# A change to a kernel

A Trainium2 kernel in raw Bass. Each change is traced through the code before it is run; then its result is given, and at the end why.

## The inputs

From the reference program:

~~~python
kernel_name = 'mk_gnn_ffn_d2_gnn_r32_990f7c'
~~~

The reference program's inputs, by name, type and shape:

~~~text
x: float32 [3125, 256]
src: int32 [53125]
dst: int32 [53125]
edge_weight: float32 [53125]
L0_gnn_W1: float32 [256, 1024]
L0_gnn_b1: float32 [1024]
L0_gnn_gamma: float32 [1024]
L0_gnn_beta: float32 [1024]
L0_gnn_W2: float32 [1024, 256]
L0_gnn_b2: float32 [256]
L0_ffn_router_w: float32 [8, 256]
L0_ffn_w1: float32 [8, 256, 256]
L0_ffn_b1: float32 [8, 256]
L0_ffn_w2: float32 [8, 256, 256]
L0_ffn_b2: float32 [8, 256]
L1_gnn_W: float32 [256, 512]
L1_gnn_b: float32 [256]
L1_ffn_gate_w: float32 [256, 16]
L1_ffn_gate_b: float32 [16]
L1_ffn_w1: float32 [16, 256, 512]
L1_ffn_b1: float32 [16, 512]
L1_ffn_w2: float32 [16, 512, 256]
L1_ffn_b2: float32 [16, 256]
L1_ffn_gamma: float32 [256]
L1_ffn_beta: float32 [256]
~~~

## The kernel

This version passes the check below. Parts that the changes do not touch are left out, as marked.

~~~python
import concourse.bass as bass
from concourse import mybir
from contextlib import ExitStack
fp32 = mybir.dt.float32
fp16 = mybir.dt.float16
i32 = mybir.dt.int32
u32 = mybir.dt.uint32
ALU = mybir.AluOpType
ACT = mybir.ActivationFunctionType
AX = mybir.AxisListType
ds = bass.ds
N = 3125
D = 256
NE = 53125
P = 125
T = N // P
# ... lines 17 to 23 left out
ROUNDS = -(-NE // WIN)
NE_PAD = 25 * WIN
NE_LEN = NE_PAD + ROUNDS * WIN
NO_NODE = 1 << 20
REGION = -(-N // 128) * 128 + 128
# ... lines 29 to 34 stand in the diff
PROJECT = ((0, 1, 2, 3), (4, 5, 6, 7), (8, 9, 10, 11), (12, 13, 14, 15), (16, 17, 18, 19), (20, 21, 22), (23, 24))
GROUP_TILES = 8
PARTS_OF_BLOCK = (0, 4, 8, 12, 16, 19, 22, T)
class Programs:
    def sync(self, body):
# ... lines 40 to 55 left out
def gnn_moe(nc, x, src, dst, edge_weight, L0_gnn_W1, L0_gnn_b1, L0_gnn_gamma, L0_gnn_beta, L0_gnn_W2,
# ... lines 57 to 63 left out
    with ctx:
# ... lines 65 to 69 left out
        def sem(name):
            s = nc.alloc_semaphore(f"{name}_{stage[0]}_{part[0]}")
            stage_sems.append(s)
            return s
# ... lines 74 to 87 left out
        ewl_dram = dram("ewl_dram", [128, NSUB])
        rowl_dram = dram("rowl_dram", [128, NSUB + 1], fp16)
        coll_dram = dram("coll_dram", [128, NSUB + 1], fp16)
# ... lines 91 to 94 left out
        tok_t = sb("tok", [P, T, D + 2])
        tok = tok_t[:, :, 0:D]
        arena = sb("arena", [128, 32768])
        work = sb("work", [128, 4104])
        def view(t, at, dims, parts=128, half=False):
            size = 1
            for d in dims:
                size *= d
            flat = t[0:parts, at:at + size // 2].bitcast(fp16) if half else t[0:parts, at:at + size]
            names = "abcd"[:len(dims)]
            if len(dims) == 1:
                return flat
            return flat.rearrange(f"p ({' '.join(names)}) -> p {' '.join(names)}",
                                  **{n: d for n, d in zip(names, dims)})
# ... lines 109 to 112 left out
        rows16 = view(arena, ROWS, [KS, 2 * D + 2], half=True)
        masks16 = view(arena, ROWS + KS * (D + 1), [9, P + 1], half=True)[:, :, 0:P]
        MASKS = ROWS + 12 * (D + 1)
        edge_masks = view(arena, MASKS, [6, P + 1], half=True)[:, :, 0:P]
        MATRIX = MASKS + 6 * (P + 1) // 2
        adjacency = [view(arena, MATRIX + i * T * (P + 1) // 2, [T, P + 1], P, half=True)[:, :, 0:P] for i in range(2)]
        LISTS = MATRIX + T * (P + 1)
        row_list = view(arena, LISTS, [NSUB + 1], half=True)[:, 0:NSUB]
        col_list = view(arena, LISTS + (NSUB + 1) // 2, [NSUB + 1], half=True)[:, 0:NSUB]
        HOTS = LISTS + NSUB + 1
        col_hot = [view(arena, HOTS + i * 2 * (P + 1), [4, P + 1], half=True)[:, :, 0:P] for i in range(2)]
        assert HOTS + 4 * (P + 1) <= 32768
        x16 = xres_t[:, :, :].bitcast(fp16)
        x3 = view(arena, 16384, [T, D], P)
        w1g = view(work, 0, [DC, HID])
        list_ew = view(work, 3048, [NSUB])
# ... lines 129 to 137 left out
        before = sb("before", [P, P])
        node_row = sb("node_row", [128, P])
        node_base = sb("node_base", [128, T])
        expert_row = sb("expert_row", [128, 16])
        region_row = sb("region_row", [128, 16])
        nibble_row = sb("nibble_row", [1, MOST_TILES])
        zero_rows = sb("zero_rows", [128, D + 2])
# ... lines 145 to 150 stand in the diff
        pad_i = view(arena, 5120, [179], 25).bitcast(i32)
        pad_z = view(arena, 5376, [179], 25)
        shared = sb("shared", [128, 4 * D])
        meta_src = view(shared, 0, [U, KS]).bitcast(i32)
        meta_dst = view(shared, U * KS, [U, KS]).bitcast(i32)
# ... lines 156 to 189 left out
        psum = [ctx.enter_context(nc.psum_tensor(f"bank{i}", [128, 512], fp32)) for i in range(8)]
        s_x = [sem(f"s_x{b}") for b in range(T // U)]; s_w = sem("s_w"); s_const = sem("s_const"); s_pad = sem("s_pad")
        s_dst = sem("s_dst"); s_src = sem("s_src"); s_ew = sem("s_ew"); s_tr = sem("s_tr"); s_dve = sem("s_dve")
        s_wg = sem("s_wg"); s_next = sem("s_next"); s_dstb = sem("s_dstb")
        s_st = sem("s_st"); s_var = sem("s_var"); s_sq = sem("s_sq"); s_n = sem("s_n"); s_xn = sem("s_xn")
# ... lines 195 to 201 stand in the diff
                n[0] += 1
                ins.then_inc(s, 1)
                eng.wait_ge(s, n[0])
            link.count = n
            return link
        EC = NE // P
        dst_a = view(arena, 2048, [EC], P).bitcast(i32)
        dst_b = view(arena, 2560, [EC], P).bitcast(i32)
        dst_f = view(arena, 3072, [EC], P)
# ... lines 211 to 213 left out
        sub_f = view(arena, 9216, [EC], P)
        blk_f = view(arena, 9728, [EC], P)
        rel16 = view(arena, 10240, [EC + 1], P, half=True)[:, 0:EC]
        hits16 = view(arena, 10496, [SPAN, EC + 1], P, half=True)[:, :, 0:EC]
        past16 = view(arena, 12672, [SPAN, NSUB + 1], P, half=True)
        rec = view(arena, 16896, [EC, 3], P)
        ew_a = view(arena, 18176, [EC], P)
        lists = view(arena, 18688, [T // U, 128 * 3], P)
# ... lines 222 to 228 stand in the diff
        span_count = view(arena, 23440, [SPAN], P)
        unsorted = view(arena, 23456, [1], P)
        first_i = view(arena, 23464, [T // U], P).bitcast(i32)
        ones16 = view(arena, 23472, [2], P, half=True)
        rec_tail = view(arena, 23480, [3])
        BIG = float(3 << 22)
        setup = Programs()
        @setup.sync
        def _(sp):
            sp.dma_start(dst_a, dst.rearrange("(p c) -> p c", p=P)).then_inc(s_dst, 16)
# ... lines 239 to 247 left out
            sp.wait_ge(s_const, 4)
# ... lines 249 to 251 left out
            sp.dma_start(tail(ew_pad), pad_z[:, :]).then_inc(s_pad, 16)
            sp.dma_start(rec_dram[NE:NE + 128, :], rec_tail).then_inc(s_recd, 16)
            sp.wait_ge(s_rec, 1)
            sp.wait_ge(s_recew, 1)
# ... lines 256 to 262 stand in the diff
        @setup.scalar
        def _(act):
            act.wait_ge(s_next, 1)
            act.dma_start(dst_b[0:P - 1, :], dst[1:1 + (P - 1) * EC].rearrange("(p c) -> p c", p=P - 1)).then_inc(s_dstb, 16)
            act.dma_start(dst_b[P - 1:P, 0:EC - 1], dst[1 + (P - 1) * EC:NE].rearrange("(p c) -> p c", p=1)).then_inc(s_dstb, 16)
            act.dma_start(vec_rows[0:HC, :], L0_gnn_b1.rearrange("(m p) -> m p", p=128)).then_inc(s_w, 16)
            act.dma_start(vec_rows[HC:2 * HC, :], L0_gnn_gamma.rearrange("(m p) -> m p", p=128)).then_inc(s_w, 16)
            act.dma_start(vec_rows[2 * HC:3 * HC, :], L0_gnn_beta.rearrange("(m p) -> m p", p=128)).then_inc(s_w, 16)
            act.dma_start(vec_rows[EB0:EB1, :], L0_ffn_b1.rearrange("e (c p) -> (e c) p", p=128)).then_inc(s_w, 16)
            act.dma_start(vec_rows[EB1:VROWS, :], L1_ffn_b1.rearrange("e (c p) -> (e c) p", p=128)).then_inc(s_w, 16)
            act.dma_start(router[:, :], L0_ffn_router_w).then_inc(s_w, 16)
            act.dma_start(w1g, L0_gnn_W1.rearrange("(c p) h -> p c h", p=128)).then_inc(s_wg, 16)
# ... lines 275 to 280 stand in the diff
                act.wait_ge(s_var, (b + 1) * U)
                nc.scalar.activation(mean_v[:, b * U:(b + 1) * U], mv[:, b * U:(b + 1) * U, 1], ACT.Sqrt,
                                     bias=eps[0:P, :]).then_inc(s_sq, 1)
                if b:
                    for t in range((b - 1) * U, b * U):
                        act.wait_ge(s_n, t + 1)
                        nc.scalar.copy(x16[:, t, 0:D], tok[:, t, :]).then_inc(s_hi, 1)
            for t in range(T - U, T):
                act.wait_ge(s_n, t + 1)
                nc.scalar.copy(x16[:, t, 0:D], tok[:, t, :]).then_inc(s_hi, 1)
            for n in range(T // U):
                act.wait_ge(s_lt, n + 1)
                act.wait_ge(s_lcopy, n + 1)
                nc.scalar.copy(list_ew[:, n * P:(n + 1) * P], psum[n][:, 2 * P:3 * P]).then_inc(s_lew, 1)
            act.wait_ge(s_wg, 16 * 4)
        @setup.gpsimd
        def _(pool):
            pool.memset(dst_b, NO_NODE).then_inc(s_next, 1)
            pool.memset(pad_i[:, :], NO_NODE).then_inc(s_const, 1)
# ... lines 300 to 306 stand in the diff
            pool.iota(iota_sub, [[1, NSUB + 1]], base=0, channel_multiplier=0,
                      allow_small_or_imprecise_dtypes=True).then_inc(s_const, 1)
            pool.memset(ident[:, :], 0.0).then_inc(s_const, 1)
            pool.memset(ones[:, :], 1.0).then_inc(s_const, 1)
            pool.memset(eps[:, :], LN_EPS).then_inc(s_const, 1)
# ... lines 312 to 318 stand in the diff
                      allow_small_or_imprecise_dtypes=True).then_inc(s_const, 1)
            pool.iota(node_row[:, :], [[1, P]], base=0, channel_multiplier=0,
                      allow_small_or_imprecise_dtypes=True).then_inc(s_const, 1)
            pool.iota(node_base[:, :], [[P, T]], base=0, channel_multiplier=0,
                      allow_small_or_imprecise_dtypes=True).then_inc(s_const, 1)
            pool.iota(region_row[:, :], [[REGION, 16]], base=0, channel_multiplier=0,
                      allow_small_or_imprecise_dtypes=True).then_inc(s_const, 1)
            pool.iota(tile_start[:, :], [[128, MOST_TILES]], base=0, channel_multiplier=0,
                      allow_small_or_imprecise_dtypes=True).then_inc(s_const, 1)
            pool.memset(degree[:, :], 0.0).then_inc(s_const, 1)
            pool.iota(tok_t[:, :, D], [[2 * P, T]], base=0, channel_multiplier=2,
                      allow_small_or_imprecise_dtypes=True)
            for k in range(4):
                pool.memset(nibble_row.rearrange("p (n k) -> p n k", k=4)[:, :, k], float(16 ** k)).then_inc(s_const, 1)
            pool.wait_ge(s_const, 13)
            pool.affine_select(out=before[:, :], in_=before[:, :], compare_op=ALU.is_gt, fill=0.0,
                               base=0, pattern=[[1, P]], channel_multiplier=-1).then_inc(s_const, 1)
            def low_parts(b):
                pool.wait_ge(s_x[b], 32)
                pool.wait_ge(s_n, (b + 1) * U)
                pool.memset(x16[:, b * U:(b + 1) * U, 2 * D:2 * D + 1], 1.0).then_inc(s_lo_one, 1)
                for t in range(b * U, (b + 1) * U):
                    pool.wait_ge(s_hi, t + 1)
# ... lines 342 to 354 stand in the diff
            pe.wait_ge(s_const, 11)
            pe.wait_ge(s_w, 16 * 6)
            nc.tensor.transpose(psum[7][:, 0:VROWS], vec_rows[:, :], ident[0:VROWS, 0:VROWS])
            for c in range(DC):
                last = nc.tensor.transpose(psum[6][:, c * E0:(c + 1) * E0], router[:, c * 128:(c + 1) * 128], ident[0:E0, 0:E0])
            last.then_inc(s_tr, 1)
            for lo, hi, bank in ((0, 500, 4), (500, NSUB + 1, 5)):
                for k in range(SPAN):
                    if bank == 4:
                        pe.wait_ge(s_spread, k + 1)
                    last = nc.tensor.matmul(psum[bank][0:1, 0:hi - lo], ones16[0:P, 0:1], past16[:, k, lo:hi],
# ... lines 366 to 377 left out
                for f in range(3):
                    last = nc.tensor.transpose(psum[b][:, f * P:(f + 1) * P], listed[0:P, b, :, f], ident[0:P, 0:P])
                last.then_inc(s_lt, 1)
        @setup.vector
        def _(dve):
# ... lines 383 to 390 stand in the diff
            link.count[0] += 1
            link(nc.vector.tensor_scalar(rel16, sub_f, sub_f[:, 0:1], None, ALU.subtract))
            for k in range(SPAN):
                nc.vector.tensor_scalar(hits16[:, k, :], rel16, float(k), 0.0, ALU.is_equal, ALU.add,
                                        accum_out=span_count[:, k:k + 1]).then_inc(s_dve, 1)
                link.count[0] += 1
            for k in range(SPAN):
                dve.wait_ge(s_dve, link.count[0] - SPAN + k + 1)
                nc.vector.tensor_scalar(past16[:, k, :], iota_sub, span_at[:, k:k + 1], span_count[:, k:k + 1],
                                        ALU.is_gt, ALU.mult).then_inc(s_spread, 1)
            dve.wait_ge(s_src, 16)
            link(nc.vector.tensor_copy(src_f, src_a))
            link(nc.vector.tensor_scalar(blk_f, src_f, 1.0 / P, -(P // 2) / P, ALU.mult, ALU.add))
# ... lines 404 to 411 stand in the diff
            dve.sem_inc(s_table, 1)
            dve.wait_ge(s_counts, 2)
            nc.vector.tensor_copy(first_i, psum[4][0:P, 0:T // U]).then_inc(s_col, 1)
            dve.wait_ge(s_dstb, 32)
            link(nc.vector.tensor_copy(later[:, 0, :], dst_b))
            link(nc.vector.tensor_copy(later[:, 1, :], dst_a))
            link(nc.vector.tensor_tensor(later[:, 1, :], later[:, 0, :], later[:, 1, :], ALU.is_lt))
            nc.vector.tensor_reduce(unsorted, later[:, 1, :], AX.X, ALU.add).then_inc(s_first, 1)
            link(nc.vector.tensor_tensor(gaps[:, 0:NSUB], table[:, 1:NSUB + 1], table[:, 0:NSUB], ALU.subtract))
            link(nc.vector.tensor_reduce(scal[:, 2:3], gaps[:, 0:NSUB], AX.X, ALU.max))
            link(nc.vector.tensor_scalar(scal[:, 2:3], scal[:, 2:3], 128.0, None, ALU.is_gt))
            link(nc.vector.tensor_tensor(gaps[:, NSUB:NSUB + T], table[:, SUBS:NSUB + 1:SUBS], table[:, 0:NSUB:SUBS], ALU.subtract))
            link(nc.vector.tensor_reduce(scal[:, 0:1], gaps[:, NSUB:NSUB + T], AX.X, ALU.max))
            link(nc.vector.tensor_scalar(scal[:, 0:1], scal[:, 0:1], float(WIN), None, ALU.is_gt))
# ... lines 426 to 429 left out
            link(nc.vector.tensor_scalar(scal[:, 1:2], table[:, NSUB:NSUB + 1], float(NE), None, ALU.is_lt))
            link(nc.vector.tensor_tensor(scal[:, 2:3], scal[:, 2:3], scal[:, 1:2], ALU.max))
            link(nc.vector.tensor_scalar(rounds[:, 0:1], scal[:, 2:3], float(ROUNDS - 1), 1.0, ALU.mult, ALU.add))
            link(nc.vector.tensor_scalar(scal[:, 3:4], scal[:, 2:3], -1.0, 1.0, ALU.mult, ALU.add))
            link(nc.vector.tensor_copy(rounds[:, 1:2], scal[:, 3:4]))
            link(nc.vector.tensor_scalar(rounds[:, 2:3], scal[:, 2:3], float(ROUNDS), None, ALU.mult))
            link(nc.vector.tensor_scalar(starts[:, 0:T], table[:, 0:NSUB:SUBS], scal[:, 3:4], None, ALU.mult))
            dve.sem_inc(s_ready, 1)
# ... lines 438 to 444 left out
            def normalise(b):
                dve.wait_ge(s_sq, b + 1)
                nc.vector.reciprocal(rstd[:, b * U:(b + 1) * U], mean_v[:, b * U:(b + 1) * U]).then_inc(s_rs, 1)
                dve.wait_ge(s_rs, b + 1)
                for t in range(b * U, (b + 1) * U):
                    nc.vector.tensor_scalar(tok[:, t, :], xres[:, t, :], mv[:, t, 0:1], rstd[:, t:t + 1],
# ... lines 451 to 466 stand in the diff
            for n in range(T // U):
                lists_of(n)
        def first_graph_dense(s_evac):
            DW = [t for t in range(T) if t % U not in (1, 3)]
# ... lines 471 to 475 left out
            CUT = PARTS_OF_BLOCK
# ... lines 477 to 504 left out
            def when_dense(eng, body):
                eng.wait_ge(s_ready, 1)
# ... lines 507 to 510 left out
            def _(sp):
                def body():
                    for k in range(NG):
                        if k >= 3:
                            sp.wait_ge(s_used, (k - 2) * KG)
                        elif k == 2:
                            sp.wait_ge(s_lew, T // U)
                            sp.wait_ge(s_lcopy, T // U)
                            sp.wait_ge(s_lcol, T // U)
                            sp.dma_start(ewl_dram, list_ew).then_inc(s_saved, 16)
                            sp.dma_start(rowl_dram[:, 0:NSUB], row_list).then_inc(s_saved, 16)
                            sp.dma_start(coll_dram[:, 0:NSUB], col_list).then_inc(s_saved, 16)
# ... lines 523 to 545 left out
            def _(dve):
                def masks(n):
                    k, q = divmod(n, KG)
                    if q == 0:
                        dve.wait_ge(s_meta[k % 3], 32 * (k // 3 + 1))
                        nc.vector.tensor_scalar(win_local[:, k % 3, :], win_dst[:, k % 3, :], float(GW[k] * P), None,
                                                ALU.subtract).then_inc(s_local, 1)
# ... lines 553 to 555 left out
                    nc.vector.tensor_tensor(
                        edge_masks[:, n % 2 * GROUP:(n % 2 + 1) * GROUP, :], iota16[:, 0:P].unsqueeze(1).broadcast_to([128, GROUP, P]),
                        win_local[:, k % 3, GROUP * q:GROUP * (q + 1)].unsqueeze(2).broadcast_to([128, GROUP, P]),
                        ALU.is_equal).then_inc(s_mask, 1)
                def hots(b):
                    j, i = divmod(b, PARTS)
                    lo, hi = DW[j] * SUBS + CUT[i], DW[j] * SUBS + CUT[i + 1]
                    if b >= 2:
# ... lines 564 to 570 stand in the diff
                        j = DW.index(t)
                        dve.wait_ge(s_dense, j + 1)
                        if j:
                            dve.wait_ge(s_turn, order.index(DW[j - 1]) + 1)
                        acc = psum[j % 2]
                        nc.vector.tensor_copy(degree[:, t:t + 1], acc[0:P, D:D + 1])
                        nc.vector.tensor_tensor(win_sum[:, 0, :], acc[0:P, 0:D], tok[:, t, :], ALU.add).then_inc(s_dsum, 1)
                    else:
# ... lines 579 to 584 left out
                        nc.vector.tensor_tensor(win_sum[:, 1, :], acc[0:P, 0:D], tok[:, t, :], ALU.add).then_inc(s_gsum, 1)
# ... lines 586 to 605 left out
                        statistics(g, m)
                    add(GW[NG - 1])
                    add(DW[ND - 1])
                    for g, m in products(ND, 2):
                        statistics(g, m)
# ... lines 611 to 616 stand in the diff
            @dense.tensor
            def _(pe):
                def gathered(n):
                    k, q = divmod(n, KG)
                    if q == 0 and k:
# ... lines 622 to 630 left out
                def build(b):
# ... lines 632 to 634 left out
                    for n in range(CUT[b % PARTS + 1] - CUT[b % PARTS]):
                        last = nc.tensor.matmul(psum[6 + b % 2][:, n * P:(n + 1) * P], row_hot[b % 2][:, n, :], col_hot[b % 2][:, n, :],
                                                start=True, stop=True)
                    last.then_inc(s_tile, 1)
                def multiply(j, i):
# ... lines 640 to 643 left out
                    for k in range(CUT[i], CUT[i + 1]):
                        nc.tensor.matmul(psum[j % 2][0:P, 0:D + 1], adjacency[j % 2][:, k, :], x16[:, k, D:2 * D + 1],
                                         start=(k == 0), stop=False)
                        last = nc.tensor.matmul(psum[j % 2][0:P, 0:D], adjacency[j % 2][:, k, :], x16[:, k, 0:D],
# ... lines 648 to 686 left out
                        turn(t)
                    for g, m in products(ND, 2):
                        project(g, m)
                pe.wait_ge(s_vec, 2)
# ... lines 691 to 699 stand in the diff
            @dense.scalar
            def _(act):
                def evacuate(b):
                    j, i = divmod(b, PARTS)
# ... lines 704 to 707 left out
                    nc.scalar.copy(adjacency[j % 2][:, :, SUB * CUT[i]:SUB * CUT[i + 1]].rearrange("p b (k d) -> p b k d", d=SUB),
                                   psum[6 + b % 2][0:P, 0:n * P].rearrange("p (k b d) -> p b k d", k=n, d=SUB)).then_inc(s_evac, 1)
# ... lines 710 to 740 left out
                act.wait_ge(s_vec, 2)
                when_dense(act, body)
            return dense
        def first_graph_general(s_evac, built):
# ... lines 745 to 795 left out
            def _(dve):
                dve.sem_inc(s_sum, 1)
                dve.sem_inc(s_post, 1)
                def body(r, b, rb):
                    def masks(w, q):
                        x = rb * U + w
                        if q == 0:
                            dve.wait_ge(s_meta[w], (rb + 1) * 32)
                            nc.vector.tensor_scalar(dst_local[:, w, :], meta_dst[:, w, :], node_base[:, ds(b * U + w, 1)], None,
                                                    ALU.subtract).then_inc(s_local, 1)
                            dve.wait_ge(s_local, x + 1)
                        dve.wait_ge(s_used, FREE + x * KG + q - RING + 1)
                        for j in range(q * GROUP, (q + 1) * GROUP):
                            m = nc.vector.tensor_scalar(masks16[:, j % (RING * GROUP), :], iota16[:, 0:P],
                                                        dst_local[:, w, j:j + 1], None, ALU.is_equal)
                        m.then_inc(s_mask, 1)
                    def add(w):
# ... lines 813 to 818 left out
                        nc.vector.tensor_tensor(summed[:, w % 2, 0:D], acc[0:P, 0:D], tok[:, ds(b * U + w, 1), :],
# ... lines 820 to 822 left out
                    def bias(w):
                        g = rb * U + w
                        for q in range(2):
                            dve.wait_ge(s_proj, 2 * g + q + 1)
                            nc.vector.tensor_tensor(
                                h1T[:, 4 * q:4 * q + 4, ds((b * U + w) * P, P)],
                                psum[4 + q][:, 0:4 * P].rearrange("p (m n) -> p m n", m=4),
                                b1g[:, 4 * q:4 * q + 4].unsqueeze(2).broadcast_to([128, 4, P]), ALU.add).then_inc(s_post, 1)
# ... lines 831 to 886 left out
            def _(act):
                act.sem_inc(s_kept, 1)
                def body(r, b, rb):
                    for w in range(U):
                        g = rb * U + w
                        act.wait_ge(s_sum, 1 + (g + 1) * 2)
                        nc.scalar.copy(tok[:, ds(b * U + w, 1), :], summed[:, w % 2:w % 2 + 1, 0:D]).then_inc(s_kept, 1)
# ... lines 894 to 897 left out
        def second_graph_dense():
            DW = [t for t in range(T) if t % U in (1, 3)]
# ... lines 900 to 905 left out
            CUT = PARTS_OF_BLOCK
# ... lines 907 to 918 left out
            rows_of = view(arena, 8274, [NSUB + 1], half=True)[:, 0:NSUB]
            cols_16 = view(arena, 8590, [NSUB + 1], half=True)[:, 0:NSUB]
            cols_of = view(arena, 8906, [NSUB])
            ew_of = view(arena, 9532, [NSUB])
# ... lines 923 to 930 left out
            s_local = sem("s_local"); s_mask = sem("s_mask"); s_used = sem("s_used"); s_lists = sem("s_lists"); s_cols = sem("s_cols")
# ... lines 932 to 968 left out
            def _(dve):
                def masks(n):
                    k, q = divmod(n, KG)
                    if q == 0:
                        dve.wait_ge(s_meta[k % 3], 48 * (k // 3 + 1))
                        nc.vector.tensor_scalar(win_local[:, k % 3, :], win_dst[:, k % 3, :], float(GW[k] * P), None,
                                                ALU.subtract).then_inc(s_local, 1)
# ... lines 976 to 978 left out
                    for j in range(GROUP * q, GROUP * q + GROUP):
                        last = nc.vector.tensor_scalar(edge_w[:, n % MASKS_AHEAD * GROUP + j % GROUP, :], node_row[:, :],
                                                       win_local[:, k % 3, j:j + 1], win_ew[:, k % 3, j:j + 1], ALU.is_equal, ALU.mult)
                    last.then_inc(s_mask, 1)
                def hots(b):
                    j, i = divmod(b, PARTS)
                    lo, hi = DW[j] * SUBS + CUT[i], DW[j] * SUBS + CUT[i + 1]
                    if b >= 2:
                        dve.wait_ge(s_tile, b - 1)
                    nc.vector.tensor_tensor(arena_hot[b % 2][:, 0:hi - lo, :], iota16.unsqueeze(1).broadcast_to([128, hi - lo, 128]),
                                            rows_of[:, lo:hi].unsqueeze(2).broadcast_to([128, hi - lo, 128]), ALU.is_equal)
                    for k in range(lo, hi):
                        last = nc.vector.tensor_scalar(arena_col[b % 2][:, k - lo, :], node_row[:, :], cols_of[:, k:k + 1],
                                                       ew_of[:, k:k + 1], ALU.is_equal, ALU.mult)
                    last.then_inc(s_hot, 1)
                def finish(n):
                    t = order[n]
                    dve.wait_ge(s_proj, n + 1)
                    nc.vector.tensor_tensor(relu_in[:, n % 2, :], psum[5 - n % 2 * 2][0:P, 0:D], gb_bc[0:P, :],
                                            ALU.add).then_inc(s_relu, 1)
                    dve.wait_ge(s_relu, n + 1)
# ... lines 1000 to 1006 stand in the diff
                    for s in range(LAST):
                        for n in groups_at(s):
                            masks(n)
                        if s + PARTS < SLOTS:
# ... lines 1011 to 1015 left out
            def _(pe):
# ... lines 1017 to 1035 left out
                def multiply(j, i):
# ... lines 1037 to 1040 left out
                    for k in range(CUT[i], CUT[i + 1]):
                        last = nc.tensor.matmul(psum[j % 2][0:P, 0:D], weighted[j % 2][:, k, :], tok[:, k, :],
# ... lines 1043 to 1045 left out
                def turn(n):
# ... lines 1047 to 1049 left out
                    for c in range(2 * DC):
                        frm = tok[:, order[n], c * 128:(c + 1) * 128] if c < DC else hm[:, n % 3, (c - DC) * 128:(c - DC + 1) * 128]
# ... lines 1052 to 1077 left out
            def _(act):
                def evacuate(b):
# ... lines 1080 to 1084 left out
                    nc.scalar.copy(weighted[j % 2][:, :, SUB * CUT[i]:SUB * CUT[i + 1]].rearrange("p b (k d) -> p b k d", d=SUB),
                                   psum[6 + b % 2][0:P, 0:n * P].rearrange("p (k b d) -> p b k d", k=n, d=SUB)).then_inc(s_evac, 1)
                def average(n):
# ... lines 1088 to 1096 left out
                    nc.scalar.activation(hm[:, n % 3, :], bank[0:P, 0:D], ACT.Copy, scale=rdegree[:, t:t + 1]).then_inc(s_mean, 1)
                def copies(n):
# ... lines 1099 to 1102 left out
                    for c in range(DC):
                        scaled = nc.scalar.activation(turned[n % 2][:, DC + c, :], psum[4][:, (DC + c) * P:(DC + c + 1) * P], ACT.Copy,
                                                      scale=g_col[:, c:c + 1])
                    scaled.then_inc(s_ht, 1)
                def body():
                    act.dma_start(rows_of, rowl_dram[:, 0:NSUB]).then_inc(s_lists, 16)
                    act.dma_start(cols_16, coll_dram[:, 0:NSUB]).then_inc(s_lists, 16)
# ... lines 1110 to 1126 left out
        def second_graph_general():
# ... lines 1128 to 1179 left out
            def _(dve):
                def zero():
                    nc.vector.memset(tok[:, :, :], 0.0).then_inc(s_zeroed, 1)
# ... lines 1183 to 1185 left out
                def body(r, g, t, w, rb):
                    dve.wait_ge(s_meta[w], (rb + 1) * META)
                    nc.vector.tensor_scalar(dst_local[:, w, :], meta_dst[:, w, :], node_base[:, ds(t, 1)], None,
                                            ALU.subtract).then_inc(s_local, 1)
                    dve.wait_ge(s_local, g + 1)
                    for j in range(KS):
                        if j % GROUP == 0:
                            dve.wait_ge(s_used, FREE + (g - 1) * GROUPS + j // GROUP + 1)
                        mask = nc.vector.tensor_scalar(masks[:, j, :], node_row[:, :], dst_local[:, w, j:j + 1],
                                                       meta_ew[:, w, j:j + 1], ALU.is_equal, ALU.mult)
# ... lines 1196 to 1201 left out
                    nc.vector.tensor_tensor(summed[:, w % 2, 0:D], psum[w % 2][0:P, 0:D], tok[:, ds(t, 1), :],
                                            ALU.add).then_inc(s_sum, 1)
                    dve.wait_ge(s_sum, 1 + g + 1)
                    nc.vector.tensor_scalar(hm[:, w % 2, :], summed[:, w % 2, 0:D], rdegree[:, ds(t, 1)], None,
                                            ALU.mult).then_inc(s_mean, 1)
# ... lines 1207 to 1243 left out
            def _(act):
# ... lines 1245 to 1250 left out
                def body(r, g, t, w, rb):
                    act.wait_ge(s_sum, 1 + g + 1)
                    nc.scalar.copy(tok[:, ds(t, 1), :], summed[:, w % 2:w % 2 + 1, 0:D]).then_inc(s_kept, 1)
                    act.wait_ge(s_t, TURNED + g + 1)
                    nc.scalar.copy(hT[:, 0:DC, :], psum[2][:, 0:DC * P].rearrange("p (c n) -> p c n", c=DC))
                    for c in range(DC):
                        scaled = nc.scalar.activation(hT[:, DC + c, :], psum[2][:, (DC + c) * P:(DC + c + 1) * P], ACT.Copy,
                                                      scale=g_col[:, c:c + 1])
# ... lines 1259 to 1261 left out
        def dispatch(layer, E, F, w1, w2, softmax_first, s_tiles, s_weights, s_routed):
# ... lines 1263 to 1288 left out
            ends = [small([E]), small([E])]; base = small([E]); adj = small([E], 1)
# ... lines 1290 to 1292 left out
            def over(a, n=T, p=P):
                return a.unsqueeze(1).broadcast_to([p, n, E])
# ... lines 1295 to 1330 left out
            def _(act):
                def batch_norm(b):
                    for m in range(HC):
                        part = h1T[:, m, EDGE[b] * P:EDGE[b + 1] * P]
                        nc.scalar.activation(part, part, ACT.Relu, bias=bn_shift[:, m:m + 1],
                                             scale=bn_scale[:, m:m + 1]).then_inc(s_norm, 1)
# ... lines 1337 to 1370 left out
            def _(pool):
                if first:
                    pool.memset(zero_rows[:, 0:D], 0.0).then_inc(s_zero, 1)
                    pool.iota(zero_rows[:, D:D + 1], [[0, 1]], base=1 << 20, channel_multiplier=0,
# ... lines 1375 to 1386 left out
            def _(pe):
# ... lines 1388 to 1405 left out
                def transposes_and_logits(b):
                    for t in span(b):
# ... lines 1408 to 1410 left out
                        for c in range(DC):
                            last = nc.tensor.transpose(psum[2 + t % 2][:, c * P:(c + 1) * P], tok[:, t, c * 128:(c + 1) * 128],
# ... lines 1413 to 1449 left out
            def _(dve):
# ... lines 1451 to 1466 left out
                def normalise(b):
# ... lines 1468 to 1470 left out
                    for t in span(b):
                        nc.vector.tensor_scalar(tok[:, t, :], xres[:, t, :], mv[:, t, 0:1], rstd[:, t:t + 1],
                                                ALU.subtract, ALU.mult).then_inc(s_tok, 1)
                def choose(b):
# ... lines 1475 to 1490 left out
                    link(nc.vector.tensor_tensor(sel[:, r, :, :], expert_row[0:P, 0:E].unsqueeze(1).unsqueeze(1).broadcast_to([P, n_b, 2, E]),
                                                 idf[:, r, :].unsqueeze(3).broadcast_to([P, n_b, 2, E]), ALU.is_equal))
# ... lines 1493 to 1497 left out
                def places(b):
# ... lines 1499 to 1503 left out
                    link(nc.vector.tensor_tensor(picked[:, r, :, :], sel[:, r, :, :],
                                                 posf[:, r, :].unsqueeze(2).broadcast_to([P, n_b, 2, E]), ALU.mult))
                    link(nc.vector.tensor_reduce(place[:, r, :], picked[:, r, :, :], AX.X, ALU.add))
                    nc.vector.tensor_copy(pos_in[:, r, :], place[:, r, :]).then_inc(s_pos, 1)
                if first:
# ... lines 1509 to 1511 left out
                    scale = chain(dve, s_bn)
                    scale.count[0] = HC
                    scale(nc.vector.reciprocal(bn_scale[:, :], bn_shift[:, :]))
                    scale(nc.vector.tensor_tensor(bn_scale[:, :], bn_scale[:, :], gam, ALU.mult))
                    scale(nc.vector.tensor_tensor(bn_shift[:, :], bnmv[:, :, 0], bn_scale[:, :], ALU.mult))
                    scale(nc.vector.tensor_tensor(bn_shift[:, :], bet, bn_shift[:, :], ALU.subtract))
# ... lines 1518 to 1560 left out
                nc.vector.tensor_tensor(ex[:, :, 0:n], v8[:, :, 0:n], v8[:, :, 0:1].broadcast_to([P, T, n]), ALU.subtract).then_inc(s_shift, 1)
# ... lines 1562 to 1570 left out
                link(nc.vector.tensor_tensor(base, q, padded, ALU.subtract))
                link(nc.vector.tensor_scalar(filled, q[0:1, E - 1:E], float((GROUP_TILES - 1 - tail_tiles(E)) * 128), None, ALU.add))
# ... lines 1573 to 1575 left out
                link(nc.vector.tensor_tensor(adj, region_row[0:1, 0:E], base[0:1, :], ALU.subtract))
                link(nc.vector.tensor_tensor(tcmp, over(q[0:1, :], NT, 1),
                                             tile_start[:, 0:NT].unsqueeze(2).broadcast_to([1, NT, E]), ALU.is_le))
                link(nc.vector.tensor_reduce(tcount, tcmp, AX.X, ALU.add))
                link(nc.vector.tensor_scalar(tile_e[:, 0:NT], tcount, float(E - 1), None, ALU.min))
                link(nc.vector.tensor_tensor(nibble, tile_e[:, 0:NT], nibble_row[:, 0:NT], ALU.mult))
                link(nc.vector.tensor_reduce(word, nibble.rearrange("p (n k) -> p n k", k=4), AX.X, ALU.add))
                link(nc.vector.tensor_copy(tile_word[:, 0:NT // 4], word))
                link(nc.vector.tensor_tensor(tcmp, over(expert_row[0:1, 0:E], NT, 1), tcount.unsqueeze(2).broadcast_to([1, NT, E]), ALU.is_equal))
                link(nc.vector.tensor_tensor(tcmp, tcmp, over(adj, NT, 1), ALU.mult))
                link(nc.vector.tensor_scalar(valid, tcount, float(E), None, ALU.is_lt))
                link(nc.vector.tensor_reduce(tcount, tcmp, AX.X, ALU.add))
                link(nc.vector.tensor_tensor(tcount, tcount, tile_start[:, 0:NT], ALU.add))
                link(nc.vector.scalar_tensor_tensor(tcount, tcount, -float(E * REGION), valid, ALU.add, ALU.mult))
                link(nc.vector.tensor_scalar(tile_row[:, 0:NT], tcount, float(E * REGION), None, ALU.add))
                dve.sem_inc(s_tiles, 1)
                dve.wait_ge(s_ex, 1)
                if softmax_first:
                    link(nc.vector.tensor_reduce(zs, ex, AX.X, ALU.add))
                    link(nc.vector.reciprocal(zs, zs))
                    link(nc.vector.tensor_tensor(ex[:, :, 0:2], ex[:, :, 0:2], zs.unsqueeze(2).broadcast_to([P, T, 2]), ALU.mult))
# ... lines 1597 to 1600 left out
                link(nc.vector.tensor_tensor(wts[:, :, :], ex[:, :, 0:2], zs.unsqueeze(2).broadcast_to([P, T, 2]), ALU.mult))
                link(nc.vector.tensor_tensor(picked, sel, wts[:, :, :].unsqueeze(3).broadcast_to([P, T, 2, E]), ALU.mult))
# ... lines 1603 to 1605 left out
        def experts_stage(layer, E, F, w1, w2, act_fn, s_tiles, s_weights, s_routed, s_result, s_sum, s_v):
# ... lines 1607 to 1788 left out
            def _(pool):
                pool.iota(spare_row, [[128, MOST_TILES]], base=2 * N, channel_multiplier=1,
# ... lines 1791 to 1795 left out
                def more_rows(t):
                    other = tok[:, t, :] if layer == 0 else fbet_bc[0:P, :]
# ... lines 1798 to 1817 left out
        def combine(layer, E, NT, b2, s_weights, s_result, s_sum, s_v):
# ... lines 1819 to 1827 left out
            total = xres if first else tok
# ... lines 1829 to 1845 left out
            def _(sp):
# ... lines 1847 to 1852 left out
                for b in range(B):
                    sp.wait_ge(s_n, BATCH[b + 1])
                    for p0, p1 in ((0, 112), (112, P)):
                        sp.dma_start(to[p0:p1, BATCH[b]:BATCH[b + 1], :], tok[p0:p1, BATCH[b]:BATCH[b + 1], :]).then_inc(s_io, 16)
# ... lines 1857 to 1886 left out
            def _(act):
# ... lines 1888 to 1904 left out
                def normalise(t):
                    if t in BATCH:
                        act.wait_ge(s_shift, BATCH.index(t) + 1)
                    nc.scalar.activation(tok[:, t, :], total[:, t, :], ACT.Identity, scale=rstd[:, t:t + 1],
# ... lines 1909 to 1912 left out
                for t in range(T):
                    loaded(act, t)
                    nc.scalar.activation(y_in[:, t, 0, :], y_in[:, t, 0, :], ACT.Copy, scale=wts[:, t, 0:1]).then_inc(s_scaled, 1)
# ... lines 1916 to 1929 left out
            def _(pool):
# ... lines 1931 to 1938 left out
                def residual(t):
                    pool.wait_ge(s_gain, t + 1)
                    pool.tensor_tensor(tok[:, t, :], tok[:, t, :], xres[:, t, :], ALU.add).then_inc(s_n, 1)
# ... lines 1942 to 1954 left out
            def _(dve):
                def second_scaled(t):
                    loaded(dve, t)
                    dve.wait_ge(s_bb, t + 1)
                    nc.vector.scalar_tensor_tensor(y_in[:, t, 1, :], y_in[:, t, 1, :], wts[:, t, 1:2], psum[2 + t % 4][0:P, 0:D],
                                                   ALU.mult, ALU.add).then_inc(s_two, 1)
# ... lines 1961 to 1974 left out
                def scales(b):
# ... lines 1976 to 1979 left out
                    nc.vector.scalar_tensor_tensor(shift_v[:, r], mv[:, r, 0], -1.0, rstd[:, r], ALU.mult, ALU.mult).then_inc(s_shift, 1)
                def gain(t):
# ... lines 1982 to 1984 left out
                    nc.vector.tensor_tensor(tok[:, t, :], tok[:, t, :], fgam_bc[0:P, :], ALU.mult).then_inc(s_gain, 1)
# ... lines 1986 to 2021 left out
        def routing(E):
            return (wts_all, pos_in_all, comb_all[0:P, 0:T * E].rearrange("p (t e) -> p t e", e=E),
# ... lines 2024 to 2128 left out
~~~

## The check

Each version is built for the chip and then run in the instruction-level simulator with its race detector on. The run must end, and the outputs must be finite and agree with the reference within bounds. A version can fail by a data race, a semaphore race, a deadlock, NaN or inf, wrong values, a read of memory that it has not written, or a refusal by the build. The simulator fills memory that was never written with NaN and refuses most reads of bytes that still belong to an earlier tile.

## Change 1, to the kernel above

~~~diff
--- before.py
+++ after.py
@@ -29,6 +29,8 @@
 U = 5
 LN_EPS = 1e-5
 SUB = 5
+PART = 16
+STEP = 32
 SUBS = P // SUB
 NSUB = T * SUBS
 SPAN = 10
@@ -145,6 +147,7 @@
         comb_all = sb("comb_all", [128, T * 16])
         row_hot = [view(t, 0, [4, 128], half=True) for t in (zero_rows, comb_all)]
         iota16 = view(comb_all, 256, [128], half=True)
+        parts16 = view(comb_all, 320, [128], half=True)
         fgam_bc = zero_rows[:, 0:D]
         tile_start = sb("tile_start", [1, MOST_TILES])
         eps = sb("eps", [128, 1])
@@ -195,7 +198,7 @@
         s_hi = sem("s_hi"); s_rs = sem("s_rs"); s_lo = sem("s_lo")
         s_spread = sem("s_spread"); s_counts = sem("s_counts"); s_table = sem("s_table"); s_col = sem("s_col"); s_first = sem("s_first")
         s_recew = sem("s_recew"); s_rec = sem("s_rec"); s_recd = sem("s_recd"); s_list = sem("s_list"); s_lt = sem("s_lt")
-        s_code = sem("s_code"); s_lcopy = sem("s_lcopy"); s_lcol = sem("s_lcol"); s_lew = sem("s_lew"); s_lo_one = sem("s_lo_one"); s_vec = sem("s_vec"); s_ready = sem("s_ready")
+        s_low = sem("s_low"); s_parts = sem("s_parts"); s_lcopy = sem("s_lcopy"); s_lcol = sem("s_lcol"); s_lew = sem("s_lew"); s_lo_one = sem("s_lo_one"); s_vec = sem("s_vec"); s_ready = sem("s_ready")
         def chain(eng, s):
             n = [0]
             def link(ins):
@@ -222,7 +225,6 @@
         listed = view(arena, 18688, [T // U, 128, 3], P)
         iota_sub = view(arena, 20736, [NSUB + 1], P, half=True)
         kilo = view(arena, 21120, [P])
-        codes = view(arena, 21376, [T // U, P])
         table = view(arena, 22016, [NSUB + 1], 1)
         gaps = view(arena, 22656, [NSUB + T], 1)
         span_at = view(arena, 23424, [SPAN], P)
@@ -256,7 +258,10 @@
             sp.dma_start(rec_dram[0:NE, :].rearrange("(p c) r -> p c r", p=P), rec).then_inc(s_recd, 16)
             xn_rows = xn16_dram.rearrange("(t p) d -> p t d", p=P)
             for b in range(T // U):
-                sp.wait_ge(s_lo, (b + 1) * U)
+                if b == 2:
+                    sp.wait_ge(s_low, U)
+                else:
+                    sp.wait_ge(s_lo, (b + (b < 2)) * U)
                 for p0, p1 in ((0, 112), (112, P)):
                     sp.dma_start(xn_rows[p0:p1, b * U:(b + 1) * U, :], x16[p0:p1, b * U:(b + 1) * U, 0:2 * D]).then_inc(s_xn, 16)
             sp.wait_ge(s_pad, 16 * 6)
@@ -275,6 +280,8 @@
             act.dma_start(gateT[1][:, :, :], L1_ffn_gate_w.rearrange("(c p) e -> p c e", p=128)).then_inc(s_wg, 16)
             act.dma_start(gateb_bc[:, :], L1_ffn_gate_b.partition_broadcast(128)).then_inc(s_wg, 16)
             act.dma_start(i_first[:, :], src[0:1].rearrange("(a n) -> a n", a=1)).then_inc(s_wg, 16)
+            act.wait_ge(s_const, 24)
+            nc.scalar.activation(parts16, iota16, ACT.Copy, scale=1.0 / PART).then_inc(s_parts, 1)
             act.wait_ge(s_ew, 16)
             nc.scalar.copy(rec[:, :, 2], ew_a).then_inc(s_recew, 1)
             for b in range(T // U):
@@ -300,7 +307,7 @@
             pool.memset(pad_z[:, :], 0.0).then_inc(s_const, 1)
             pool.memset(rec_tail, 0.0).then_inc(s_const, 1)
             pool.wait_ge(s_const, 3)
-            pool.memset(rec_tail[:, 0:1], float(1 << 23)).then_inc(s_const, 1)
+            pool.memset(rec_tail[:, 0:1], float(NSUB * STEP + 8192)).then_inc(s_const, 1)
             pool.memset(ones16, 1.0).then_inc(s_const, 1)
             pool.iota(expert_row[:, :], [[1, 16]], base=0, channel_multiplier=0,
                       allow_small_or_imprecise_dtypes=True).then_inc(s_const, 1)
@@ -312,7 +319,7 @@
             pool.wait_ge(s_const, 10)
             pool.affine_select(out=ident[:, :], in_=ident[:, :], compare_op=ALU.not_equal, fill=1.0,
                                base=0, pattern=[[-1, 128]], channel_multiplier=1).then_inc(s_const, 1)
-            pool.iota(kilo, [[1024, P]], base=0, channel_multiplier=0,
+            pool.iota(kilo, [[STEP, P]], base=0, channel_multiplier=0,
                       allow_small_or_imprecise_dtypes=True).then_inc(s_const, 1)
             pool.memset(before[:, :], 1.0).then_inc(s_const, 1)
             pool.iota(iota16, [[1, 128]], base=0, channel_multiplier=0,
@@ -342,13 +349,14 @@
                     pool.tensor_tensor(x16[:, t, D:2 * D], tok[:, t, :], x16[:, t, 0:D], ALU.subtract).then_inc(s_lo, 1)
             low_parts(0)
             low_parts(1)
+            pool.memset(x16[:, 2 * U:3 * U, 2 * D:2 * D + 1], 1.0).then_inc(s_lo_one, 1)
             pool.wait_ge(s_col, 1)
             pool.wait_ge(s_recd, 32)
             for b in range(T // U):
                 nc.gpsimd.indirect_dma_start(
                     out=lists[:, b, :], out_offset=None, in_=rec_dram[:, :],
                     in_offset=bass.IndirectOffsetOnAxis(ap=first_i[:, b:b + 1], axis=0)).then_inc(s_list, 16)
-            for b in range(2, T // U):
+            for b in range(3, T // U):
                 low_parts(b)
         @setup.tensor
         def _(pe):
@@ -383,8 +391,8 @@
             link = chain(dve, s_dve)
             dve.wait_ge(s_const, 7)
             dve.wait_ge(s_dst, 16)
-            link(nc.vector.tensor_copy(dst_f, dst_a))
-            link(nc.vector.tensor_scalar(sub_f, dst_f, 1.0 / SUB, -(SUB // 2) / SUB, ALU.mult, ALU.add))
+            link(nc.vector.tensor_scalar(dst_f, dst_a, 1.0 / PART, None, ALU.mult))
+            link(nc.vector.tensor_scalar(sub_f, dst_f, PART / SUB, -(SUB // 2) / SUB, ALU.mult, ALU.add))
             link(nc.vector.tensor_scalar(sub_f, sub_f, BIG, None, ALU.add))
             link(nc.vector.tensor_scalar(sub_f, sub_f, BIG, None, ALU.subtract))
             nc.vector.tensor_scalar(span_at, expert_row[0:P, 0:SPAN], sub_f[:, 0:1], None, ALU.add).then_inc(s_dve, 1)
@@ -404,8 +412,8 @@
             link(nc.vector.tensor_scalar(blk_f, blk_f, BIG, None, ALU.add))
             link(nc.vector.tensor_scalar(blk_f, blk_f, BIG, None, ALU.subtract))
             nc.vector.scalar_tensor_tensor(rec[:, :, 1], blk_f, -float(P), src_f, ALU.mult, ALU.add)
-            link(nc.vector.scalar_tensor_tensor(dst_f, sub_f, float(1024 - SUB), dst_f, ALU.mult, ALU.add))
-            nc.vector.scalar_tensor_tensor(rec[:, :, 0], blk_f, float(SUB), dst_f, ALU.mult, ALU.add).then_inc(s_rec, 1)
+            link(nc.vector.scalar_tensor_tensor(dst_f, sub_f, STEP - SUB / PART, dst_f, ALU.mult, ALU.add))
+            nc.vector.scalar_tensor_tensor(rec[:, :, 0], blk_f, SUB / PART, dst_f, ALU.mult, ALU.add).then_inc(s_rec, 1)
             dve.wait_ge(s_counts, 1)
             nc.vector.tensor_copy(table[:, 0:500], psum[4][0:1, 0:500])
             link(nc.vector.tensor_copy(table[:, 500:NSUB + 1], psum[5][0:1, 0:NSUB + 1 - 500]))
@@ -451,16 +459,19 @@
                                             ALU.subtract, ALU.mult).then_inc(s_n, 1)
             def lists_of(b):
                 dve.wait_ge(s_lt, b + 1)
-                nc.vector.scalar_tensor_tensor(codes[:, b, :], psum[b][:, 0:P], -float(1024 * P * b), kilo, ALU.add,
-                                               ALU.subtract).then_inc(s_code, 1)
+                nc.vector.scalar_tensor_tensor(col_list[:, b * P:(b + 1) * P], psum[b][:, 0:P], -float(STEP * P * b), kilo, ALU.add,
+                                               ALU.subtract).then_inc(s_lcol, 1)
                 nc.vector.tensor_copy(row_list[:, b * P:(b + 1) * P], psum[b][:, P:2 * P]).then_inc(s_lcopy, 1)
-                dve.wait_ge(s_code, b + 1)
-                nc.vector.tensor_scalar(col_list[:, b * P:(b + 1) * P], codes[:, b, :], 2000.0, -2000.0, ALU.min, ALU.max).then_inc(s_lcol, 1)
+            def low_parts(b):
+                for t in range(b * U, (b + 1) * U):
+                    dve.wait_ge(s_hi, t + 1)
+                    nc.vector.tensor_tensor(x16[:, t, D:2 * D], tok[:, t, :], x16[:, t, 0:D], ALU.subtract).then_inc(s_low, 1)
             statistics(0)
             for b in range(1, T // U):
                 statistics(b)
                 normalise(b - 1)
             normalise(T // U - 1)
+            low_parts(2)
             dve.wait_ge(s_tr, 1)
             nc.vector.tensor_copy(vecs[:, :], psum[7][:, 0:VROWS]).then_inc(s_vec, 1)
             nc.vector.tensor_copy(gateT[0][:, :, :], psum[6][:, 0:DC * E0].rearrange("p (c e) -> p c e", c=DC)).then_inc(s_vec, 1)
@@ -564,7 +575,7 @@
                         dve.wait_ge(s_tile, b - 1)
                     nc.vector.tensor_tensor(row_hot[b % 2][:, 0:hi - lo, :], iota16.unsqueeze(1).broadcast_to([128, hi - lo, 128]),
                                             row_list[:, lo:hi].unsqueeze(2).broadcast_to([128, hi - lo, 128]), ALU.is_equal)
-                    nc.vector.tensor_tensor(col_hot[b % 2][:, 0:hi - lo, :], iota16[:, 0:P].unsqueeze(1).broadcast_to([128, hi - lo, P]),
+                    nc.vector.tensor_tensor(col_hot[b % 2][:, 0:hi - lo, :], parts16[:, 0:P].unsqueeze(1).broadcast_to([128, hi - lo, P]),
                                             col_list[:, lo:hi].unsqueeze(2).broadcast_to([128, hi - lo, P]), ALU.is_equal).then_inc(s_hot, 1)
                 def add(t):
                     if t in DW:
@@ -611,6 +622,7 @@
                 dve.wait_ge(s_lcopy, T // U)
                 dve.wait_ge(s_lcol, T // U)
                 dve.wait_ge(s_const, 24)
+                dve.wait_ge(s_parts, 1)
                 for i in range(PARTS):
                     hots(i)
                 when_dense(dve, body)
@@ -691,9 +703,10 @@
                 for i in range(PARTS):
                     build(i)
                 pe.wait_ge(s_wg, 16 * 4)
-                pe.wait_ge(s_lo, T)
+                pe.wait_ge(s_lo, T - U)
+                pe.wait_ge(s_low, U)
                 pe.wait_ge(s_lo_one, T // U)
-                pe.wait_ge(s_code, T // U)
+                pe.wait_ge(s_lcol, T // U)
                 pe.wait_ge(s_lcopy, T // U)
                 pe.wait_ge(s_lew, T // U)
                 when_dense(pe, body)
@@ -1000,7 +1013,7 @@
                     nc.vector.scalar_tensor_tensor(xres[:, t, :], relu_in[:, n % 2, :], 0.0, xres[:, t, :], ALU.max, ALU.add)
                 def body():
                     dve.wait_ge(s_lists, 48)
-                    nc.vector.tensor_copy(cols_of, cols_16).then_inc(s_cols, 1)
+                    nc.vector.tensor_scalar(cols_of, cols_16, float(PART), None, ALU.mult).then_inc(s_cols, 1)
                     dve.wait_ge(s_cols, 1)
                     for i in range(PARTS):
                         hots(i)
~~~

### Trace

1. Hunks in order.
- New constants PART=16, STEP=32.
- `parts16` is a new view of `comb_all` at word 320.
- `s_code` goes; `s_low` and `s_parts` come.
- The `codes` view in `arena` goes.
- sync: the `s_lo` waits before the `xn16_dram` stores change, with `s_low` for b=2.
- scalar: an activation writes `parts16`.
- gpsimd: the `rec_tail` value and the `kilo` step change; a memset for tiles 10..14 is added; low_parts(2) leaves the loop.
- vector, setup: `dst_f`, `sub_f` and `rec[:, :, 0]` are scaled by 1/16; `lists_of` writes `col_list` directly; low_parts(2) runs here.
- dense stage: `hots` compares with `parts16`; the waits of vector and tensor change.
- second graph: `cols_of` becomes `cols_16` times 16.

2. Space. `comb_all` has T*16 = 400 words. `row_hot[1]` takes 4*128 fp16 = 256 words, `iota16` takes 256..319, and `parts16` takes 320..383. All are disjoint and inside 400. The second graph uses `iota16` but not `parts16`, so a later overwrite of 320..383 by the routing view does not touch a read of it.

3. Who writes `parts16` first? ACT waits `s_const` 24. Counting the increments: memsets 1-3, `rec_tail` 4, `ones16` 5, `expert_row` 6, `iota_sub` 7, `ident` 8, `ones` 9, `eps` 10, select 11, `kilo` 12, `before` 13, `iota16` 14, `node_row` 15, `node_base` 16, `region_row` 17, `tile_start` 18, `degree` 19, nibbles 20-23, select 24. So 24 is the total and covers `iota16`. Up to there gpsimd waits only on `s_const` 3, 10 and 13, so ACT cannot be part of a cycle at this point. The readers, `hots` in the dense stage, sit behind `dve.wait_ge(s_parts, 1)`. Copy with an immediate scale fits ACT. c/16 for c up to 127 needs 7 significant bits, exact in fp16.

4. Arithmetic of the code. dst/16 is exact in fp32. `sub_f` = dst*3.2/16 - 0.4 is (dst-2)/5, at most 0.4 from floor(dst/5), so adding and subtracting BIG = 1.5*2^23 still rounds to the floor. STEP - SUB/PART = 31.6875. The next result is 31.6875*sub + dst/16 = 32*sub + r/16 with r in 0..4. Adding blk*5/16 gives 32*sub + c/16, c = 5*blk + r in 0..124, so at most 7.75. The largest is near 19976 with four fraction bits, exact in fp32. An int32 input to a vector tensor_scalar already occurs with `meta_dst`, and `later` reads `dst_a` itself, not the scaled `dst_f`.

5. Does the fp16 write of `col_list` need the lost min/max clamp? The list index is b*125+l. Subtracting 4000*b and `kilo[l]` = 32*l leaves 32*(sub-n) + c/16. For sub = n this is 0..7.75, exact in fp16. For sub > n it is at least 32. For sub < n it is at most -24.25. The padding is 625*32+8192 = 28192 and at most that after subtraction, below the fp16 maximum 65504; the lowest is about -19968. Rounding at those sizes cannot land in 0..7.75. The old tail of 2^23 would overflow, but that memset was changed too. Nothing becomes infinite, and no foreign entry equals a value in `parts16`.

6. Is `kilo` complete before `lists_of`? The vector engine waits only `s_const` 7 itself. However, gpsimd passes `pool.wait_ge(s_const, 13)` before the gathers, and with its increments in order 13 lies past `kilo` at 12. `lists_of` needs `s_lt`, from transposes of the gathered `listed`. The tensor engine's wait on `s_list` is in lines left out; the data chain is otherwise the one that carried `kilo` before.

7. PSUM banks 0..4. DVE reads `psum[b]` in the scalar_tensor_tensor, then in the copy that increments `s_lcopy`. ACT reads `psum[n]` only after `s_lcopy` n+1. The Trainium skill's PSUM page calls the ScalarE/VectorE queues strict FIFO and wants the increment on the producing instruction; both DVE reads are in that order, with the signal on the later one. The tensor engine formerly waited `s_code` 5, `s_lcopy` 5, `s_lew` 5; now `s_lcol` 5 sits on the instruction that replaced the codes read. All three readers stay covered.

8. `col_list` readers: sync waits `s_lcol` 5 before `coll_dram`, and the vector engine waits `s_lcol` 5 before `hots`. There are five calls of `lists_of`, each with one increment.

9. Counts of the low parts. gpsimd runs b=0,1,3,4, so `s_lo` goes 5, 10, 15, 20. sync waits (b+(b<2))*5: b=0 gives 5, b=1 gives 10, b=3 gives 15, b=4 gives 20. For b=2 it waits `s_low` 5, and DVE increments once for each of t = 10..14. The tensor engine waits `s_lo` T-U = 20 and `s_low` 5. `s_lo_one`: two, the new memset, two more = 5 = T//U. Any further `s_lo` wait in left-out lines cannot be judged.

10. Could the new memset collide? It writes fp16 column 512 of tiles 10..14 without waiting `s_x[2]` or `s_n` 15. x data fills D fp32 words, fp16 columns 0..511; ACT writes 0..255, DVE 256..511. The bytes are disjoint. The old memset likewise ran beside ACT's `x16[:, t, 0:D]` copies without an order between them. Only the tensor engine's `D:2*D+1` operand needs it, behind `s_lo_one` 5.

11. DVE low_parts(2): writes `x16[:, t, D:2*D]`, the upper half of the fp32 x row. Its earlier readers are statistics and normalise on the same engine. `dve.wait_ge(s_hi, t + 1)` follows ACT's copy, which follows `s_n` t+1, so normalise has completed. ACT's `s_hi` 11..15 is issued in its loop trip b=3, after `s_var` 20; DVE has by then issued all statistics and normalise calls. ACT's earlier waits are `s_const` and `s_ew`. Hence no cycle. fp32 minus fp16 into fp16, both SBUF inputs at partition 0, suits DVE with no quadrant mismatch.

12. sync now blocks at b=2 for DVE. The `rec_dram` store that the gathers need is issued above that loop, so gpsimd's `s_recd` 32 does not wait on it. DVE waits next for `s_tr` and `s_lt`, neither needing the `xn16_dram` stores in printed lines.

13. Second graph: `cols_16` times 16 returns 0..124 for real entries; foreign ones are at least 512 or negative. `node_row` 0..124 matches only real ones. fp16 input and fp32 output are legal for tensor_scalar.

14. Weighing: no printed line leaves a fault. The riskiest access is DVE's write over the x row in low_parts(2), closed by `dve.wait_ge(s_hi, t + 1)` before it and by `s_low` at both readers. The remaining doubt is waits in left-out lines. The forecast is a pass.

Verdict before the run: it passes the check (chance of passing: 88 in 100).

### Result

The version passed the check.

## Why change 1 passed

A near version produced NaN or inf:

~~~text
NonfiniteError: arena has 48 nonfinite elements, 0.06%
~~~

From that version to this one (the hunks that bear on the fault; 7 others are left out):

~~~diff
--- before.py
+++ after.py
@@ -30,4 +30,6 @@
 LN_EPS = 1e-5
 SUB = 5
+PART = 16
+STEP = 32
 SUBS = P // SUB
 NSUB = T * SUBS
@@ -303,5 +308,5 @@
             pool.memset(rec_tail, 0.0).then_inc(s_const, 1)
             pool.wait_ge(s_const, 3)
-            pool.memset(rec_tail[:, 0:1], float(1 << 23)).then_inc(s_const, 1)
+            pool.memset(rec_tail[:, 0:1], float(NSUB * STEP + 8192)).then_inc(s_const, 1)
             pool.memset(ones16, 1.0).then_inc(s_const, 1)
             pool.iota(expert_row[:, :], [[1, 16]], base=0, channel_multiplier=0,
@@ -315,5 +320,5 @@
             pool.affine_select(out=ident[:, :], in_=ident[:, :], compare_op=ALU.not_equal, fill=1.0,
                                base=0, pattern=[[-1, 128]], channel_multiplier=1).then_inc(s_const, 1)
-            pool.iota(kilo, [[1024, P]], base=0, channel_multiplier=0,
+            pool.iota(kilo, [[STEP, P]], base=0, channel_multiplier=0,
                       allow_small_or_imprecise_dtypes=True).then_inc(s_const, 1)
             pool.memset(before[:, :], 1.0).then_inc(s_const, 1)
@@ -408,6 +413,6 @@
             link(nc.vector.tensor_scalar(blk_f, blk_f, BIG, None, ALU.subtract))
             nc.vector.scalar_tensor_tensor(rec[:, :, 1], blk_f, -float(P), src_f, ALU.mult, ALU.add)
-            link(nc.vector.scalar_tensor_tensor(dst_f, sub_f, float(1024 - SUB), dst_f, ALU.mult, ALU.add))
-            nc.vector.scalar_tensor_tensor(rec[:, :, 0], blk_f, float(SUB), dst_f, ALU.mult, ALU.add).then_inc(s_rec, 1)
+            link(nc.vector.scalar_tensor_tensor(dst_f, sub_f, STEP - SUB / PART, dst_f, ALU.mult, ALU.add))
+            nc.vector.scalar_tensor_tensor(rec[:, :, 0], blk_f, SUB / PART, dst_f, ALU.mult, ALU.add).then_inc(s_rec, 1)
             dve.wait_ge(s_counts, 1)
             nc.vector.tensor_copy(table[:, 0:500], psum[4][0:1, 0:500])
@@ -455,5 +460,5 @@
             def lists_of(b):
                 dve.wait_ge(s_lt, b + 1)
-                nc.vector.scalar_tensor_tensor(col_list[:, b * P:(b + 1) * P], psum[b][:, 0:P], -float(1024 * P * b), kilo, ALU.add,
+                nc.vector.scalar_tensor_tensor(col_list[:, b * P:(b + 1) * P], psum[b][:, 0:P], -float(STEP * P * b), kilo, ALU.add,
                                                ALU.subtract).then_inc(s_lcol, 1)
                 nc.vector.tensor_copy(row_list[:, b * P:(b + 1) * P], psum[b][:, P:2 * P]).then_inc(s_lcopy, 1)
~~~

The danger is in `lists_of`, where codes now go straight into the fp16 view `col_list`. The kernel before the change kept them in fp32 `codes` and clamped them with `2000.0, -2000.0, ALU.min, ALU.max` before fp16.

The near version had already dropped that clamp, but kept `float(1 << 23)` in `rec_tail`, step 1024 in `kilo` and `-float(1024 * P * b)`. A padding record read by the last list, n = 624, then gives 8388608 - 1024*624 = 7749632. Fp16 ends at 65504, so the store gives inf in a view of `arena`.

The message, 48 nonfinite elements in `arena`, 0.06%, fits. 48 of the 128*625 = 80000 entries of `col_list` is 0.06%, and 48 would be the padding of a last list that holds 80 of 128 real records. That pairing is likely; the message names no instruction.

The line that keeps it right is `pool.memset(rec_tail[:, 0:1], float(NSUB * STEP + 8192))` with STEP = 32. Padding is 28192, and 28192 - 19968 = 8224 in the last list: finite, and far from 0..7.75, the values of `parts16[:, 0:P]` that `hots` compares. Real codes 32*sub + c/16 are exact, so matching still works. The fp16 limit comes from the format; the values come from the code.

On a chip. No chip run of this version is shown, and a pass in the simulator leaves that open.

The trace in hindsight. The forecast was right. Step 5 decided it: it noticed the lost clamp, bounded the codes and named the old 2^23 tail as the overflow, which the near version's run bears out. Step 4's exactness figures recount correctly.

Step 1 is false where it says that `sub_f` and `rec[:, :, 0]` are scaled by 1/16: `sub_f` still ends as floor(dst/5), as step 4 works out, and `rec[:, :, 0]` goes from 1024*sub + c to 32*sub + c/16.

Step 11 is false in "DVE has by then issued all statistics and normalise calls": `s_var` 20 needs only statistics(0) to statistics(3), and statistics(4), normalise(3) and normalise(4) may still follow. The absence of a cycle stands, because DVE runs low_parts(2) after `normalise(T // U - 1)`. The step's list of ACT's earlier waits is also short: it omits `act.wait_ge(s_next, 1)`, which gpsimd's first memset meets, and the `s_var` and `s_n` waits of the earlier loop trips.

Step 6 takes gpsimd's increments to be in order and, like steps 9 and 12, leans on left-out lines. The pass settles those doubts for the simulator only.

To carry over. When a change drops a clamp and writes codes straight to fp16, compute the largest value, padding sentinel included, against 65504. Then check that rounded foreign codes cannot equal a value being matched.
